# Second-layer finishing add moved from the Vector engine to GpSimd, and the start-up order of statistics, routing and transposes rearranged

A Trainium2 kernel in raw Bass, reviewed for correctness before it was run.

## The reference

~~~python
import numpy as np
import jax
import jax.numpy as jnp
def _softmax(x, axis=-1):
    return jax.nn.softmax(x, axis=axis)
def _gelu(x):
    return jax.nn.gelu(x, approximate=True)
def _silu(x):
    return jax.nn.silu(x)
def _sigmoid(x):
    return jax.nn.sigmoid(x)
def _layernorm(x, axis=-1, eps=1e-05):
    m = jnp.mean(x, axis=axis, keepdims=True)
    v = jnp.var(x, axis=axis, keepdims=True)
    return (x - m) / jnp.sqrt(v + eps)
def _scatter_add(tgt, idx, src, axis=0):
    return tgt.at[idx].add(src)
def _segment_sum(src, seg, n):
    return jax.ops.segment_sum(src, seg, n)
kernel_name = 'mk_macaron_d1_jaxref_r8_033e99'
def setup_inputs(seed: int=0):
    np.random.seed(seed)
    _w = jnp.asarray
    def _L0_attn_setup():
        import jax, jax.numpy as jnp
        import numpy as np
        D_MODEL = 128
        D_STATE = 16
        EXPAND = 2
        D_HEAD = 64
        D_CONV = 4
        FFN = 352
        NORMALIZE_BC = True
        D_INNER = EXPAND * D_MODEL
        N_HEADS = D_INNER // D_HEAD
        EPS = 1e-06
        def _rmsnorm(x, w):
            v = jnp.mean(x * x, axis=-1, keepdims=True)
            return x * jax.lax.rsqrt(v + EPS) * w
        def _mixer(x, in_proj_w, conv_w, conv_b, A_log, dt_bias, D, out_proj_w):
            b, l, _ = x.shape
            zxbcdt = x @ in_proj_w.T
            z, xBC, dt_raw = jnp.split(zxbcdt, [D_INNER, 2 * D_INNER + 2 * D_STATE], axis=-1)
            xp = jnp.pad(xBC, ((0, 0), (D_CONV - 1, 0), (0, 0)))
            y = conv_b + sum((xp[:, k:k + l, :] * conv_w[:, k] for k in range(D_CONV)))
            xBC = jax.nn.silu(y)
            u, Bm, Cm = jnp.split(xBC, [D_INNER, D_INNER + D_STATE], axis=-1)
            if NORMALIZE_BC:
                Bm = Bm / (jnp.linalg.norm(Bm, axis=-1, keepdims=True) + EPS)
                Cm = Cm / (jnp.linalg.norm(Cm, axis=-1, keepdims=True) + EPS)
            dt = jax.nn.softplus(dt_raw + dt_bias)
            A = jnp.exp(A_log)
            u = u.reshape(b, l, N_HEADS, D_HEAD)
            def step(carry, inp):
                w, ys = carry
                dt_t, B_t, C_t, u_t = inp
                S = 1.0 / (1.0 + dt_t[:, :, None] ** 2 * A[None])
                Sb = S[:, :, None, :]
                dtb = dt_t[:, :, None, None]
                Ab = A[None, :, None, :]
                Bu = B_t[:, None, None, :] * u_t[..., None]
                w = Sb * (w - dtb * Ab * ys + dtb * Bu)
                ys = ys + dtb * w
                o = jnp.einsum('bhdn,bn->bhd', ys, C_t)
                return ((w, ys), o)
            init = (jnp.zeros((b, N_HEADS, D_HEAD, D_STATE), x.dtype), jnp.zeros((b, N_HEADS, D_HEAD, D_STATE), x.dtype))
            xs = (dt.transpose(1, 0, 2), Bm.transpose(1, 0, 2), Cm.transpose(1, 0, 2), u.transpose(1, 0, 2, 3))
            _, ys = jax.lax.scan(step, init, xs)
            ys = ys.transpose(1, 0, 2, 3) + D[None, None, :, None] * u
            out = ys.reshape(b, l, D_INNER) * jax.nn.silu(z)
            return out @ out_proj_w.T
        key = jax.random.key(seed)
        ks = jax.random.split(key, 12)
        B, L = (4, 256)
        proj_dim = 2 * D_INNER + 2 * D_STATE + N_HEADS
        conv_ch = D_INNER + 2 * D_STATE
        s = lambda k, shape, sc: jax.random.normal(k, shape, jnp.float32) * sc
        return {'x': s(ks[0], (B, L, D_MODEL), 1.0), 'norm1_w': jnp.ones((D_MODEL,), jnp.float32), 'in_proj_w': s(ks[1], (proj_dim, D_MODEL), D_MODEL ** (-0.5)), 'conv_w': s(ks[2], (conv_ch, D_CONV), 0.3), 'conv_b': jnp.zeros((conv_ch,), jnp.float32), 'A_log': s(ks[3], (N_HEADS, D_STATE), 0.5), 'dt_bias': s(ks[4], (N_HEADS,), 0.5), 'D': s(ks[5], (N_HEADS,), 1.0), 'out_proj_w': s(ks[6], (D_MODEL, D_INNER), D_INNER ** (-0.5)), 'norm2_w': jnp.ones((D_MODEL,), jnp.float32), 'gate_w': s(ks[7], (FFN, D_MODEL), D_MODEL ** (-0.5)), 'up_w': s(ks[8], (FFN, D_MODEL), D_MODEL ** (-0.5)), 'down_w': s(ks[9], (D_MODEL, FFN), FFN ** (-0.5))}
    _L0_attn_in = _L0_attn_setup()
    def _L0_ffn_setup():
        import jax, jax.numpy as jnp
        import numpy as np
        D_MODEL = 128
        HIDDEN = 256
        N_EXPERTS = 8
        TOP_K = 2
        key = jax.random.key(seed)
        ks = jax.random.split(key, 9)
        s = 0.02
        x = jax.random.normal(ks[0], (4, 256, D_MODEL), dtype=jnp.float32)
        sw1 = jax.random.normal(ks[1], (D_MODEL, HIDDEN), dtype=jnp.float32) * s
        sw2 = jax.random.normal(ks[2], (D_MODEL, HIDDEN), dtype=jnp.float32) * s
        sw3 = jax.random.normal(ks[3], (HIDDEN, D_MODEL), dtype=jnp.float32) * s
        ew1 = jax.random.normal(ks[4], (N_EXPERTS, D_MODEL, HIDDEN), dtype=jnp.float32) * s
        ew2 = jax.random.normal(ks[5], (N_EXPERTS, D_MODEL, HIDDEN), dtype=jnp.float32) * s
        ew3 = jax.random.normal(ks[6], (N_EXPERTS, HIDDEN, D_MODEL), dtype=jnp.float32) * s
        rw = jax.random.normal(ks[7], (D_MODEL, N_EXPERTS), dtype=jnp.float32) * s
        rb = jax.random.normal(ks[8], (N_EXPERTS,), dtype=jnp.float32) * s
        return {'x': x, 'sw1': sw1, 'sw2': sw2, 'sw3': sw3, 'ew1': ew1, 'ew2': ew2, 'ew3': ew3, 'rw': rw, 'rb': rb}
    _L0_ffn_in = _L0_ffn_setup()
    _d = {'L0_attn_x': _L0_attn_in['x'], 'L0_attn_norm1_w': _L0_attn_in['norm1_w'], 'L0_attn_in_proj_w': _L0_attn_in['in_proj_w'], 'L0_attn_conv_w': _L0_attn_in['conv_w'], 'L0_attn_conv_b': _L0_attn_in['conv_b'], 'L0_attn_A_log': _L0_attn_in['A_log'], 'L0_attn_dt_bias': _L0_attn_in['dt_bias'], 'L0_attn_D': _L0_attn_in['D'], 'L0_attn_out_proj_w': _L0_attn_in['out_proj_w'], 'L0_attn_norm2_w': _L0_attn_in['norm2_w'], 'L0_attn_gate_w': _L0_attn_in['gate_w'], 'L0_attn_up_w': _L0_attn_in['up_w'], 'L0_attn_down_w': _L0_attn_in['down_w'], 'L0_ffn_sw1': _L0_ffn_in['sw1'], 'L0_ffn_sw2': _L0_ffn_in['sw2'], 'L0_ffn_sw3': _L0_ffn_in['sw3'], 'L0_ffn_ew1': _L0_ffn_in['ew1'], 'L0_ffn_ew2': _L0_ffn_in['ew2'], 'L0_ffn_ew3': _L0_ffn_in['ew3'], 'L0_ffn_rw': _L0_ffn_in['rw'], 'L0_ffn_rb': _L0_ffn_in['rb']}
    _x0 = _d['L0_attn_x']
    _d['L0_attn_x'] = jax.random.normal(jax.random.fold_in(jax.random.key(seed), 1), (4, 1024, 128), dtype=_x0.dtype)
    del _x0
    return _d
def reference(L0_attn_x, L0_attn_norm1_w, L0_attn_in_proj_w, L0_attn_conv_w, L0_attn_conv_b, L0_attn_A_log, L0_attn_dt_bias, L0_attn_D, L0_attn_out_proj_w, L0_attn_norm2_w, L0_attn_gate_w, L0_attn_up_w, L0_attn_down_w, L0_ffn_sw1, L0_ffn_sw2, L0_ffn_sw3, L0_ffn_ew1, L0_ffn_ew2, L0_ffn_ew3, L0_ffn_rw, L0_ffn_rb):
    def _L0_attn_ref(x, norm1_w, in_proj_w, conv_w, conv_b, A_log, dt_bias, D, out_proj_w, norm2_w, gate_w, up_w, down_w):
        import jax, jax.numpy as jnp
        import numpy as np
        D_MODEL = 128
        D_STATE = 16
        EXPAND = 2
        D_HEAD = 64
        D_CONV = 4
        FFN = 352
        NORMALIZE_BC = True
        D_INNER = EXPAND * D_MODEL
        N_HEADS = D_INNER // D_HEAD
        EPS = 1e-06
        def _rmsnorm(x, w):
            v = jnp.mean(x * x, axis=-1, keepdims=True)
            return x * jax.lax.rsqrt(v + EPS) * w
        def _mixer(x, in_proj_w, conv_w, conv_b, A_log, dt_bias, D, out_proj_w):
            b, l, _ = x.shape
            zxbcdt = x @ in_proj_w.T
            z, xBC, dt_raw = jnp.split(zxbcdt, [D_INNER, 2 * D_INNER + 2 * D_STATE], axis=-1)
            xp = jnp.pad(xBC, ((0, 0), (D_CONV - 1, 0), (0, 0)))
            y = conv_b + sum((xp[:, k:k + l, :] * conv_w[:, k] for k in range(D_CONV)))
            xBC = jax.nn.silu(y)
            u, Bm, Cm = jnp.split(xBC, [D_INNER, D_INNER + D_STATE], axis=-1)
            if NORMALIZE_BC:
                Bm = Bm / (jnp.linalg.norm(Bm, axis=-1, keepdims=True) + EPS)
                Cm = Cm / (jnp.linalg.norm(Cm, axis=-1, keepdims=True) + EPS)
            dt = jax.nn.softplus(dt_raw + dt_bias)
            A = jnp.exp(A_log)
            u = u.reshape(b, l, N_HEADS, D_HEAD)
            def step(carry, inp):
                w, ys = carry
                dt_t, B_t, C_t, u_t = inp
                S = 1.0 / (1.0 + dt_t[:, :, None] ** 2 * A[None])
                Sb = S[:, :, None, :]
                dtb = dt_t[:, :, None, None]
                Ab = A[None, :, None, :]
                Bu = B_t[:, None, None, :] * u_t[..., None]
                w = Sb * (w - dtb * Ab * ys + dtb * Bu)
                ys = ys + dtb * w
                o = jnp.einsum('bhdn,bn->bhd', ys, C_t)
                return ((w, ys), o)
            init = (jnp.zeros((b, N_HEADS, D_HEAD, D_STATE), x.dtype), jnp.zeros((b, N_HEADS, D_HEAD, D_STATE), x.dtype))
            xs = (dt.transpose(1, 0, 2), Bm.transpose(1, 0, 2), Cm.transpose(1, 0, 2), u.transpose(1, 0, 2, 3))
            _, ys = jax.lax.scan(step, init, xs)
            ys = ys.transpose(1, 0, 2, 3) + D[None, None, :, None] * u
            out = ys.reshape(b, l, D_INNER) * jax.nn.silu(z)
            return out @ out_proj_w.T
        h = x + _mixer(_rmsnorm(x, norm1_w), in_proj_w, conv_w, conv_b, A_log, dt_bias, D, out_proj_w)
        hn = _rmsnorm(h, norm2_w)
        ffn = jax.nn.silu(hn @ gate_w.T) * (hn @ up_w.T) @ down_w.T
        return h + ffn
    def _L0_ffn_ref(x, sw1, sw2, sw3, ew1, ew2, ew3, rw, rb):
        import jax, jax.numpy as jnp
        import numpy as np
        D_MODEL = 128
        HIDDEN = 256
        N_EXPERTS = 8
        TOP_K = 2
        shared = jnp.einsum('bth,hd->btd', jax.nn.silu(jnp.einsum('btd,dh->bth', x, sw1)) * jnp.einsum('btd,dh->bth', x, sw2), sw3)
        probs = jax.nn.softmax(jnp.einsum('btd,de->bte', x, rw) + rb, axis=-1)
        w, idx = jax.lax.top_k(probs, TOP_K)
        w = w / jnp.sum(w, axis=-1, keepdims=True)
        gates = jnp.sum(w[..., None] * jax.nn.one_hot(idx, N_EXPERTS, dtype=x.dtype), axis=-2)
        h = jax.nn.silu(jnp.einsum('btd,edh->beth', x, ew1)) * jnp.einsum('btd,edh->beth', x, ew2)
        eout = jnp.einsum('beth,ehd->betd', h, ew3)
        routed = jnp.einsum('betd,bte->btd', eout, gates)
        return shared + routed
    x = L0_attn_x
    x = x + 0.5 * _L0_ffn_ref(_layernorm(x, axis=-1), L0_ffn_sw1, L0_ffn_sw2, L0_ffn_sw3, L0_ffn_ew1, L0_ffn_ew2, L0_ffn_ew3, L0_ffn_rw, L0_ffn_rb)
    x = x + _L0_attn_ref(_layernorm(x, axis=-1), L0_attn_norm1_w, L0_attn_in_proj_w, L0_attn_conv_w, L0_attn_conv_b, L0_attn_A_log, L0_attn_dt_bias, L0_attn_D, L0_attn_out_proj_w, L0_attn_norm2_w, L0_attn_gate_w, L0_attn_up_w, L0_attn_down_w)
    x = x + 0.5 * _L0_ffn_ref(_layernorm(x, axis=-1), L0_ffn_sw1, L0_ffn_sw2, L0_ffn_sw3, L0_ffn_ew1, L0_ffn_ew2, L0_ffn_ew3, L0_ffn_rw, L0_ffn_rb)
    return x
_drawn_inputs = setup_inputs
def setup_inputs(seed=0):
    import zlib
    import numpy as np
    out = dict(_drawn_inputs(seed))
    spreads = {'L0_attn_norm1_w': (1.0, 0.2),
     'L0_attn_conv_b': (0.0, 0.313),
     'L0_attn_norm2_w': (1.0, 0.2)}
    factors = {'L0_attn_dt_bias': 5.687,
     'L0_ffn_sw1': 8.0,
     'L0_ffn_sw2': 8.0,
     'L0_ffn_sw3': 8.0,
     'L0_ffn_ew1': 8.0,
     'L0_ffn_ew2': 8.0,
     'L0_ffn_ew3': 8.0,
     'L0_ffn_rw': 8.0,
     'L0_ffn_rb': 8.0}
    for name, (base, spread) in spreads.items():
        noise = np.random.default_rng([zlib.crc32(name.encode()), seed]).standard_normal(out[name].shape)
        drawn = base * np.exp(spread * noise) if base else spread * noise
        out[name] = jnp.asarray(drawn.astype(out[name].dtype))
    for name, factor in factors.items():
        out[name] = (out[name] * factor).astype(out[name].dtype)
    return out
~~~

## The kernel before

This version passed the check below.

Parts that the change does not touch are left out, as marked.

~~~python
import numpy as np
import concourse.bass as bass
from concourse import mybir
from contextlib import ExitStack
F32 = mybir.dt.float32
F32R = mybir.dt.float32r
U32 = mybir.dt.uint32
I16 = mybir.dt.int16
BF16 = mybir.dt.bfloat16
ALU = mybir.AluOpType
ACT = mybir.ActivationFunctionType
P = 128
TOK = 4096
BT = 512
NB = TOK // BT
TT = BT // P
HID = 256
NE = 8
WIDE = 2 * P
NT = 2 * TOK // WIDE + NE - 1
STRIDE = TOK + WIDE
DUMMY = NE * STRIDE
ROW = P + 2
XIN = 4
YRING = 4
GROUP = 16
EARLY = 5
PACED = 3
BACK = (4, NB)
LATE = 2
AHEAD = NB - LATE
LN_EPS = 1e-5
NSEQ = 4
SEQ = TOK // NSEQ
SQ = SEQ // BT
DI = 256
NH = 4
DH = DI // NH
DS = 16
TAPS = 4
CH = 32
CT = P // CH
CB = BT // CH
FF = 352
FC = 3
RMS_EPS = 1e-6
IN_COLS = 2 * DI + 2 * DS + NH
ROUND = 1.5 * 2 ** 23
TWO_PI = 6.283185
LARGEST = 5e34
C_NORM1, C_NORM2, C_CONVB, C_CONVBC, C_ALOG, C_DTB, C_D, C_OFFC, C_OFFB, C_TAPBC = 0, 1, 2, 4, 5, 6, 7, 9, 10, 11
NCOL = 15
ARENA = 9219
# ... lines 54 to 71 left out
def macaron(nc, A, out):
    ctx = ExitStack()
    with ctx:
        def sb(name, shape, dt=F32):
            return ctx.enter_context(nc.sbuf_tensor(name, shape, dt))
        def ps(name, shape):
            return ctx.enter_context(nc.psum_tensor(name, shape, F32))
        def sem(name):
            return ctx.enter_context(nc.semaphore(name))
        xs = nc.dram_tensor("xs", [DUMMY + WIDE, ROW], F32, kind="Internal").ap()
        ys = nc.dram_tensor("ys", [2 * TOK, P], F32, kind="Internal").ap()
# ... lines 83 to 121 left out
        rows = sb("rows", [P, TOK // P, ROW])
        y_in = (rows.rearrange("p t c -> p (t c)")[:, 0:4 * TT * 2 * P].rearrange("p (r t c) -> p r t c", r=4, t=TT),
                arena[:, 0:NB * TT * 2 * P].rearrange("p (r t c) -> p r t c", r=NB, t=TT))
        xt = sb("xt", [P, 2, BT])
# ... lines 126 to 262 left out
        w_hi_ready = sem("w_hi_ready")
        w_lo_ready = sem("w_lo_ready")
        mv_ready = sem("mv_ready")
        rstd_ready = sem("rstd_ready")
        rows_ready = sem("rows_ready")
        xt_ps_ready = sem("xt_ps_ready")
        xt_ready = sem("xt_ready")
        logits_ps_ready = sem("logits_ps_ready")
        logits_read = sem("logits_read")
        rx_ps_ready = sem("rx_ps_ready")
        rx_ready = sem("rx_ready")
        gap_ready = sem("gap_ready")
        tanh_ready = sem("tanh_ready")
        chosen_ready = sem("chosen_ready")
        rank_ps_ready = sem("rank_ps_ready")
        rank_read = sem("rank_read")
        pos_ready = sem("pos_ready")
        a_ps_ready = sem("a_ps_ready")
        b_ps_ready = sem("b_ps_ready")
        silu_done = sem("silu_done")
        hid_done = sem("hid_done")
        down_ps_ready = sem("down_ps_ready")
        shared_added = sem("shared_added")
        pads_ready = sem("pads_ready")
        tiles_ready = sem("tiles_ready")
        which_ready = sem("which_ready")
        t_ps_ready = sem("t_ps_ready")
        hi_ready = sem("hi_ready")
        lo_ready = sem("lo_ready")
        dest_ready = sem("dest_ready")
        up_e_ps_ready = sem("up_e_ps_ready")
        silu_e_done = sem("silu_e_done")
        hid_e_done = sem("hid_e_done")
        hi_chosen = sem("hi_chosen")
        lo_chosen = sem("lo_chosen")
        y_ps_ready = sem("y_ps_ready")
        answer_ready = sem("answer_ready")
        combined = sem("combined")
        second_scaled = sem("second_scaled")
        own_dve = sem("own_dve")
        own_pool = sem("own_pool")
        wm_in = sem("wm_in")
        conv_in = sem("conv_in")
        col_in = sem("col_in")
        mixer_const = sem("mixer_const")
        mixer_const_act = sem("mixer_const_act")
        mixer_const_dve = sem("mixer_const_dve")
        features_clear = sem("features_clear")
        (amv_ready, arstd_ready, zn_ready, zt_ps_ready, zt_ready, bc_ps_ready, dt_ps_ready, silu_bc_done,
         bct_ps_ready, bc_n2_ready, bc_norm_ready, bcn_ready, rep_ps_ready, softplus_parts, dt_ready, theta_ready,
         inv_ready, decay_args_ready, decays_ready, angle_in_ready, turns_ready, phase_c_ready, phase_b_ready,
         sine_c_done, sine_b_done, cf_ready, cfs_ready, bf_ready, cfx_ready, tm_ps_ready, tm_ready, gram_ps_ready,
         gram_ready, ds_ps_ready, state_ready, o_ps_ready, y_ready, mix_ps_ready, hmv_ready, hr_ready, hn_ready,
         hnt_ps_ready, hnt_ready, gate_ps_ready, up_ps_ready, silu_g_done, hf_ready, ffn_ps_ready, mixer_done,
         dt_read, oy_ready, chunk_logs_ready, hb_ready, state_clear, own_act, own_dve_front, own_pool_pre,
         own_pool_refs) = (sem("m_" + n) for n in (
            "amv", "arstd", "zn", "zt_ps", "zt", "bc_ps", "dt_ps", "silu_bc", "bct_ps", "bc_n2", "bc_norm", "bcn",
            "rep_ps", "softplus", "dt", "theta", "inv", "decay_args", "decays", "angle_in", "turns", "phase_c",
            "phase_b", "sine_c", "sine_b", "cf", "cfs", "bf", "cfx", "tm_ps", "tm", "gram_ps", "gram", "ds_ps",
            "state", "o_ps", "y", "mix_ps", "hmv", "hr", "hn", "hnt_ps", "hnt", "gate_ps", "up_ps", "silu_g", "hf",
            "ffn_ps", "mixer_done", "dt_read", "oy", "chunk_logs", "hb", "state_clear", "own_act", "own_dve_front",
            "own_pool_pre", "own_pool_refs"))
        u_ps_ready, z_ps_ready, silu_u_done, silu_z_done = ([sem(f"m_{n}{k}") for k in range(2)] for n in ("u_ps", "z_ps", "silu_u", "silu_z"))
        (bc_raw_ready, bc_conv_ready, bc_rep_ready, logs_ready, h_added, rep_c_read, rep_b_read, mix_read) = (
            sem("m_" + n) for n in ("bc_raw", "bc_conv", "bc_rep", "logs", "h_added", "rep_c_read", "rep_b_read", "mix_read"))
        def xt_slot(turn):
            return xt_at[turn % 4 if turn < NB + AHEAD else turn % 2]
        def turn_of(ring, call, p):
            slot = p % ring
            return call * len(range(slot, NT, ring)) + p // ring
        def after(eng, semaphore, value):
            if not (isinstance(value, int) and value <= 0):
                eng.wait_ge(semaphore, value)
        def do(work, block, *which):
            if block:
                work(*block, *which)
        def early(block):
            return block if block and SQ * block[0] + block[1] < EARLY else None
        def not_last(block):
# ... lines 342 to 345 left out
        ROUTE_CONST = 9
        MIXER_CONST = 18
# ... lines 348 to 355 left out
        def _(sp):
# ... lines 357 to 366 left out
            for n in range(2):
                es = slice(4 * n, 4 * n + 4)
                sp.dma_start(w_raw[:, es, 0:HID], A["L0_ffn_ew1"][es].rearrange("e d h -> d e h")).then_inc(experts_in[n], 16)
                sp.dma_start(w_raw[:, es, HID:], A["L0_ffn_ew2"][es].rearrange("e d h -> d e h")).then_inc(experts_in[n], 16)
# ... lines 371 to 388 left out
            for call in range(2):
# ... lines 390 to 409 left out
                for n in range(NB):
                    if n >= ring:
                        sp.wait_ge(combined, call * NB + n - ring + 1)
                    sp.dma_start(y_in[call][:, n % ring, :, :], yv[n]).then_inc(block_in[n], 16)
            for n in range(NB):
                sp.wait_ge(combined, NB + n + 1)
                sp.dma_start(ov[:, n * TT:(n + 1) * TT, :], x[:, n * TT:(n + 1) * TT, :]).then_inc(out_stored, 16)
            sp.wait_ge(out_stored, 16 * NB)
# ... lines 418 to 446 left out
        def pool_mixer(pool, ffn_own):
# ... lines 448 to 520 left out
            def gated_output(b, q, i):
                n = SQ * b + q
                at = slice(2 * i * P, 2 * (i + 1) * P)
                pool.wait_ge(oy_ready, 2 * n + i + 1)
                pool.wait_ge(silu_z_done[0], n + 1)
# ... lines 526 to 537 left out
            def h_add(b, q):
                n = SQ * b + q
                pool.wait_ge(hmv_ready, n + 1)
                at = slice(n * TT, (n + 1) * TT)
                pool.tensor_tensor(x[:, at, :], x[:, at, :], hb, ALU.add).then_inc(h_added, 1)
            def dt_sum(b, q):
# ... lines 544 to 549 left out
            def route_rstd(b, q):
                n = SQ * b + q
                if n == 0:
                    pool_rows_again(pool)
                pool_rstd(pool, ffn_own, NB + n)
            def route_scatter(b, q, k):
                pool_scatter(pool, NB + SQ * b + q, (2 * k, 2 * k + 1))
# ... lines 557 to 576 left out
        def pool_route_const(pool):
# ... lines 578 to 589 left out
            pool.memset(fill[:, :, 0:P], 0.0).then_inc(route_const, 1)
            pool.memset(fill[:, :, P:P + 1], -1.0).then_inc(route_const, 1)
            pool.memset(fill[:, :, P + 1:P + 2], float(4 * TOK)).then_inc(route_const, 1)
            pool.memset(ones[:, :], 1.0).then_inc(rank_const, 1)
            pool.memset(earlier[:, :], 1.0).then_inc(rank_const, 1)
            pool.wait_ge(rank_const, 2)
            pool.affine_select(out=earlier[:, :], in_=earlier[:, :], compare_op=ALU.is_gt, fill=0.0, base=0,
                               pattern=[[1, P]], channel_multiplier=-1).then_inc(rank_const, 1)
        def pool_rstd(pool, own, turn, blocks=1):
            at = slice(turn % NB, turn % NB + blocks)
            pool.wait_ge(mv_ready, turn + blocks)
            own.step(pool.tensor_scalar(var_eps[:, at, :], mv[:, at, :, 1], LN_EPS, None, ALU.add))
            own.settle()
            pool.tensor_tensor(rstd[:, at, :], var_eps[:, at, :], minus_half[:, 0:blocks, :], ALU.pow).then_inc(rstd_ready, blocks)
        def pool_scatter(pool, turn, which=range(2 * TT)):
            n = turn % NB
            pool.wait_ge(pos_ready, turn + 1)
            for i in which:
                if NB <= turn < NB + PACED and i % 2 == 0:
                    pool.wait_ge(scattered, 16 * (turn * 2 * TT + i))
                pool.indirect_dma_start(xs, bass.IndirectOffsetOnAxis(pos[:, n, i:i + 1], 0),
                                        rows[:, n * TT + i % TT, :], None).then_inc(scattered, 16)
        def pool_rows_again(pool):
            pool.wait_ge(combined, NB)
            pool.iota(rows[:, :, P + 1].rearrange("p (n t) -> p n t", t=TT), pattern=[[2 * BT, NB], [2, TT]], base=0, channel_multiplier=2 * TT,
                      allow_small_or_imprecise_dtypes=True).then_inc(tokens_again, 1)
        def pool_answers(pool, call, p):
            pair = call * NT + p
            pool.wait_ge(dest_ready, pair + 1)
            pool.wait_ge(answer_ready, pair + 1)
            for j in range(2):
                i = 2 * p + j
                pool.indirect_dma_start(ys, bass.IndirectOffsetOnAxis(dest[:, i:i + 1], 0),
                                        y_out[:, p % YRING, j, :], None, bounds_check=2 * TOK - 1,
                                        oob_is_err=False).then_inc(y_stored[p % YRING], 16)
        def pool_ffn(pool, own, call):
            if call == 0:
                pool_rstd(pool, own, 0)
                pool_route_const(pool)
                pool_rstd(pool, own, 1)
                for n in range(NB):
                    pool_scatter(pool, n)
                    if n == 0:
                        pool_rstd(pool, own, 2, 2)
                    if n == 1:
                        pool_rstd(pool, own, 4, 4)
                pool_clear_features(pool)
                pool_mixer_const(pool)
            else:
                for n in range(EARLY, NB):
                    pool_scatter(pool, NB + n)
            for p in range(NT):
                pool_answers(pool, call, p)
        @block.gpsimd
        def _(pool):
            own = Own(pool, own_pool)
            pool.memset(ident[:, :], 0.0).then_inc(ident_ready, 1)
            pool.memset(minus_half[:, :, :], -0.5).then_inc(ident_ready, 1)
            pool.wait_ge(ident_ready, 2)
            pool.affine_select(out=ident[:, :], in_=ident[:, :], compare_op=ALU.not_equal, fill=1.0, base=0,
                               pattern=[[-1, P]], channel_multiplier=1).then_inc(ident_ready, 1)
            pool_ffn(pool, own, 0)
            pool_mixer(pool, own)
            pool_ffn(pool, own, 1)
        def act_mixer_const(act):
            act.wait_ge(conv_in, 32)
            act.activation(w_dt.rearrange("p (h c) -> p h c", h=NH),
                           columns_in[:, IN_COLS - NH:].rearrange("p (h a) -> p h a", a=1).broadcast_to([P, NH, 2 * DS]),
                           ACT.Copy).then_inc(mixer_const_act, 1)
            act.activation(w_bc[:, :], columns_in[:, 2 * DI:2 * DI + 2 * DS], ACT.Copy).then_inc(mixer_const_act, 1)
        def act_mixer(act):
            own = Own(act, own_act)
            def step(instruction):
                own.step(instruction)
                own.settle()
            def x_tile(b, q, t):
                return x[:, (b * SQ + q) * TT + t, :]
            def z_norm(b, q):
                n = SQ * b + q
                act.wait_ge(arstd_ready, n + 1)
                after(act, zt_ps_ready, n)
                for t in range(TT):
                    r = act.activation(zn[:, t, :], x_tile(b, q, t), ACT.Identity, bias=offset[:, n % 4, 0, t:t + 1],
                                       scale=azr[:, n % 4, t:t + 1])
                r.then_inc(zn_ready, 1)
            def h_start(b, q):
                n = SQ * b + q
                act.wait_ge(arstd_ready, n + 1)
                after(act, h_added, n)
                after(act, hn_ready, n)
                for t in range(TT):
                    r = act.activation(hb[:, t, :], x_tile(b, q, t), ACT.Identity, bias=offset[:, n % 4, 1, t:t + 1],
                                       scale=arstd[:, n % 4, t:t + 1])
                r.then_inc(hb_ready, 1)
            def zt_copy(b, q):
                n = SQ * b + q
                act.wait_ge(zt_ps_ready, n + 1)
                after(act, dt_ps_ready, n)
                after(act, bc_ps_ready, n)
                for k in range(2):
                    after(act, u_ps_ready[k], n)
                    after(act, z_ps_ready[k], n)
                halo = halo_zero[:, :] if q == 0 else zt[:, BT:]
                halo_own = Steps(act, zt_ready, 2, n)
# ... lines 694 to 782 left out
            def silu_gate(b, q, c):
                n = SQ * b + q
                rows = slice(0, min(P, FF - c * P))
                act.wait_ge(gate_ps_ready, FC * n + c + 1)
                after(act, ffn_ps_ready, n)
                act.activation(hf[rows, c, :], pb["gate"][c][rows], ACT.Silu).then_inc(silu_g_done, 1)
            def c_places(b, q):
# ... lines 790 to 793 left out
                for h in range(NH):
                    rows_of = slice(h * CH, (h + 1) * CH)
                    act.activation(cfx[rows_of].rearrange("p t (j h c) -> p t j h c", j=CT, h=NH)[:, :, :, h, :],
                                   t6[q][rows_of].rearrange("p (t j c) -> p t j c", t=TT, j=CT), ACT.Copy).then_inc(cfx_ready, 1)
# ... lines 798 to 881 left out
        def act_finish(act, n):
            act.wait_ge(block_in[n], 16 * 3)
            for t in range(TT):
                second = y_in[1][:, n, t, P:2 * P]
                r = act.activation(second, second, ACT.Copy, scale=share[:, 1, n * TT + t:n * TT + t + 1])
            r.then_inc(second_scaled, 1)
        def act_ffn(act):
            act_xt(act, 0)
# ... lines 890 to 955 left out
        def dve_mixer(dve, combine, ffn_own):
# ... lines 957 to 972 left out
            def stats_of(b, q):
                n = SQ * b + q
                dve.wait_ge(combined, n + 1)
                for t in range(TT):
                    r = dve.bn_stats(astats[:, t, :], x[:, n * TT + t, :])
# ... lines 978 to 1097 left out
            def outputs(b, q, i):
                n = SQ * b + q
                dve.wait_ge(o_ps_ready, TT * n + 2 * i + 2)
                for k in range(2):
                    dve.wait_ge(silu_u_done[k], n + 1)
                at = slice(2 * i * P, 2 * (i + 1) * P)
                for k in range(2):
                    r = dve.scalar_tensor_tensor(us[:, q, k, at], us[:, q, k, at], col[:, C_D + k:C_D + k + 1],
# ... lines 1106 to 1122 left out
            def ffn_hidden(b, q, c):
                n = SQ * b + q
                rows = slice(0, min(P, FF - c * P))
                dve.wait_ge(up_ps_ready, FC * n + c + 1)
                dve.wait_ge(silu_g_done, FC * n + c + 1)
# ... lines 1128 to 1134 left out
            def route_stats(b, q):
                n = SQ * b + q
                dve.wait_ge(mixer_done, n + 1)
                dve_stats(dve, ffn_own, NB + n)
            def route_rows(b, q):
                dve_norm(dve, NB + SQ * b + q)
            def route_choice(b, q):
                dve_route(dve, ffn_own, NB + SQ * b + q, pb["rl"])
            def route_places(b, q):
                dve_places(dve, ffn_own, NB + SQ * b + q, pb["rk"])
            def body(at):
                do(b_between, at(-4))
# ... lines 1147 to 1178 left out
        def dve_w_lo(dve, e):
            dve.wait_ge(w_hi_ready, e + 1)
            dve.tensor_tensor(up_lo[:, e, :], w_raw[:, e, :], up_hi[:, e, :].bitcast(F32), ALU.subtract).then_inc(w_lo_ready, 1)
        def block_tiles(n):
            return slice(n * TT, (n + 1) * TT)
        def dve_stats(dve, own, turn):
            for t in range(TT):
                r = dve.bn_stats(stats[:, turn % NB, t, :], x[:, turn % NB * TT + t, :])
# ... lines 1187 to 1201 left out
        def dve_route(dve, own, turn, answers=ps_r):
# ... lines 1203 to 1214 left out
            own.step(r)
            dve.tensor_tensor(gap[:, block_tiles(n)], top[:, :, 0], top[:, :, 1], ALU.subtract).then_inc(gap_ready, 1)
            own.settle()
            own.step(dve.tensor_copy(top_f[:, :, :], top_i[:, :, 0:2]))
            own.step(dve.tensor_copy(rows[:, block_tiles(n), P], top_i[:, :, 0]))
            own.settle()
            shape = [P, 2, TT, NE]
# ... lines 1222 to 1226 left out
            dve.tensor_tensor(chosen[:, turn % 2, :], hot[:, turn % 2, 0, :], hot[:, turn % 2, 1, :],
                              ALU.add).then_inc(chosen_ready, 1)
        def dve_places(dve, own, turn, answers=ps_k):
            n = turn % NB
            dve.wait_ge(rank_ps_ready, turn + 1)
# ... lines 1232 to 1276 left out
        def dve_shared(dve, turn):
            n = turn % NB
            dve.wait_ge(down_ps_ready, turn + 1)
            dve.tensor_tensor(x[:, block_tiles(n), :], x[:, block_tiles(n), :],
                              ps_d.rearrange("p (t d) -> p t d", t=TT), ALU.add).then_inc(shared_added, 1)
        def dve_gates(dve, own, call):
            dve.wait_ge(tanh_ready, call + 1)
            own.step(dve.tensor_scalar(share[:, 0, :], gap_tanh[:, :], 0.25, 0.25, ALU.mult, ALU.add))
            own.step(dve.tensor_scalar(share[:, 1, :], gap_tanh[:, :], -0.25, 0.25, ALU.mult, ALU.add))
        def dve_split(dve, call, p):
            turn = call * NT + p
            dve.wait_ge(hi_ready, turn + 1)
            dve.tensor_tensor(xt_lo[:, p % 2, :], ps_tiles(p), xt_hi[:, p % 2, :].bitcast(F32),
                              ALU.subtract).then_inc(lo_ready, 1)
            dve.wait_ge(tile_in[p % XIN], 16 * (turn_of(XIN, call, p) + 1))
            dve.scalar_tensor_tensor(dest[:, 2 * p:2 * p + 2], x_tiles[:, p % XIN, :, P], tile_e[:, p:p + 1],
                                     x_tiles[:, p % XIN, :, P + 1], ALU.not_equal, ALU.add).then_inc(dest_ready, 1)
        def dve_choose(dve, call, p, which):
            turn = call * NT + p
            if p >= 2:
                dve.wait_ge(up_e_ps_ready, turn - 1)
            dve.tensor_copy(up_now[:, p % 2, 1, :],
                            up_lo[:, bass.ds(which[p], 1), :].rearrange("p a h -> p (a h)")).then_inc(lo_chosen, 1)
        def dve_hid_e(dve, call, p):
            turn = call * NT + p
            dve.wait_ge(silu_e_done, turn + 1)
            if p >= 4:
                dve.wait_ge(y_ps_ready, turn - 3)
            dve.tensor_tensor(hid_e(p), silu_a[:, p % 2, :], ps_pair[p % 2][:, 1, :], ALU.mult).then_inc(hid_e_done, 1)
        def dve_answer(dve, call, p):
            dve.wait_ge(y_ps_ready, call * NT + p + 1)
            if p >= YRING:
                dve.wait_ge(y_stored[p % YRING], 32 * turn_of(YRING, call, p))
            dve.tensor_copy(y_out[:, p % YRING, :, :], ps_answers(p).rearrange("p (j d) -> p j d", j=2)).then_inc(answer_ready, 1)
        def dve_combine(dve, own, call, n):
            dve.wait_ge(block_in[n], 16 * (call + 2))
            for k in range(2):
                for t in range(TT):
                    at = n * TT + t
                    r = dve.scalar_tensor_tensor(x[:, at, :], y_in[call][:, n % BACK[call], t, k * P:(k + 1) * P], share[:, k, at:at + 1],
                                                 x[:, at, :], ALU.mult, ALU.add)
                if k == 0:
                    own.step(r)
                    own.settle()
            r.then_inc(combined, 1)
        def dve_finish(dve, own, n):
            dve.wait_ge(block_in[n], 16 * 3)
            for t in range(TT):
                at = n * TT + t
                r = dve.scalar_tensor_tensor(x[:, at, :], y_in[1][:, n, t, 0:P], share[:, 0, at:at + 1], x[:, at, :], ALU.mult, ALU.add)
            own.step(r)
            own.settle()
            dve.wait_ge(second_scaled, n + 1)
            dve.tensor_tensor(x[:, block_tiles(n), :], x[:, block_tiles(n), :], y_in[1][:, n, :, P:2 * P], ALU.add).then_inc(combined, 1)
        def dve_ffn(dve, own):
            def arrived(n):
                dve.wait_ge(block_in[n], 16)
            arrived(0)
            dve_stats(dve, own, 0)
            dve_norm(dve, 0)
            arrived(1)
            dve_stats(dve, own, 1)
            dve.wait_ge(small_in, 32)
            dve.wait_ge(route_const, ROUTE_CONST)
            dve_route(dve, own, 0)
            dve_norm(dve, 1)
            dve_places(dve, own, 0)
            for m in (2, 3):
                arrived(m)
                dve_stats(dve, own, m)
            dve_route(dve, own, 1)
            arrived(4)
            dve_stats(dve, own, 4)
            dve_places(dve, own, 1)
            for m in range(5, NB):
                arrived(m)
                dve_stats(dve, own, m)
            dve_norm(dve, 2)
            dve_w_lo(dve, 0)
            for n in range(1, NB + 2):
                if n + 2 < NB:
                    dve_norm(dve, n + 2)
                if n + 1 < NB:
                    dve_route(dve, own, n + 1)
                if n <= NB:
                    dve_hid(dve, n - 1, 0)
                if n + 1 < NB:
                    dve_places(dve, own, n + 1)
                if n + 2 == NB:
                    dve_tiles(dve, own, 0)
                if n <= NB:
                    dve_hid(dve, n - 1, 1)
                if n >= 2:
                    dve_shared(dve, n - 2)
                if n < NB:
                    dve_w_lo(dve, n)
            dve_mixer_const(dve)
            dve_experts(dve, own, 0)
        def dve_ffn_again(dve, own):
            dve.wait_ge(mixer_done, NB)
            for n in range(AHEAD + 1):
                if n < AHEAD:
                    dve_hid(dve, NB + n, 0)
                if 1 <= n <= NB - EARLY:
                    dve_places(dve, own, NB + EARLY + n - 1)
                if n < AHEAD:
                    dve_hid(dve, NB + n, 1)
                if n == 0:
                    dve_norm(dve, NB + NB - 1)
# ... lines 1386 to 1390 left out
                    dve_tiles(dve, own, 1)
            dve_experts(dve, own, 1)
        def dve_late(dve, n):
            for k in range(2):
                if n < NB:
                    dve_hid(dve, NB + n, k)
            if n > AHEAD:
                dve_shared(dve, NB + n - 1)
        def dve_experts(dve, own, call):
            dve.wait_ge(which_ready, call + 1)
            which = which_table(mybir.EngineType.DVE, 0)
            dve.wait_ge(w_lo_ready, NE)
            dve_choose(dve, call, 0, which)
            dve_choose(dve, call, 1, which)
            dve_gates(dve, own, call)
            dve_split(dve, call, 0)
            dve_split(dve, call, 1)
            for p in range(-1, NT):
                if p + 1 < NT:
                    dve_hid_e(dve, call, p + 1)
                if p >= 0:
                    dve_answer(dve, call, p)
                if p + 3 < NT:
                    dve_split(dve, call, p + 3)
                if 2 <= p + 3 < NT:
                    if (p + 3) % GROUP == 0:
                        which += which_table(mybir.EngineType.DVE, p + 3)
                    dve_choose(dve, call, p + 3, which)
            own.settle()
        @block.vector
        def _(dve):
            own = Own(dve, own_dve)
            dve_ffn(dve, own)
            dve_mixer(dve, lambda n: dve_combine(dve, own, 0, n), own)
            dve_ffn_again(dve, own)
            dve_late(dve, AHEAD)
            for n in range(NB):
                if AHEAD + n < NB:
                    dve_late(dve, AHEAD + n + 1)
                dve_finish(dve, own, n)
        def pe_mixer_const(pe):
            pe.wait_ge(mixer_const, MIXER_CONST)
            pe.wait_ge(mixer_const_dve, 1)
            pe.wait_ge(mixer_const_act, 2)
            pe.wait_ge(wm_in, 96)
        def pe_mixer(pe):
            def transposes(target, source):
                for t in range(TT):
                    r = pe.transpose(target[:, t * P:(t + 1) * P], source(t), ident[:, :])
                return r
            def projected(target, weights, taps):
                for k in range(taps):
                    shift = k if taps > 1 else TAPS - 1
                    r = pe.matmul(target, weights(k), zt[:, shift:shift + BT], start=(k == 0), stop=(k == taps - 1))
                return r
            def z_features(b, q):
                n = SQ * b + q
                pe.wait_ge(zn_ready, n + 1)
                after(pe, zt_ready, 2 * (n - 1) + 2)
                after(pe, gram_ready, TT * (n - 2) + 1)
                transposes(pb["zt"], lambda t: zn[:, t, :]).then_inc(zt_ps_ready, 1)
            def project_dt(b, q):
                n = SQ * b + q
                pe.wait_ge(zt_ready, 2 * n + 2)
                after(pe, silu_u_done[1], n)
                after(pe, state_ready, TT * (n - 2) + 1)
                projected(pb["dt"], lambda tap: w_dt, 1).then_inc(dt_ps_ready, 1)
            def project_u(b, q, k):
                n = SQ * b + q
                pe.wait_ge(zt_ready, 2 * n + 2)
                if k == 0:
                    after(pe, silu_u_done[0], n)
                    after(pe, state_ready, TT * (n - 2) + 2)
                    after(pe, hnt_ready, n - 2)
                if k == 1:
                    after(pe, dt_read, n + 1)
                    after(pe, rep_c_read, n)
                projected(pb["u"][k], lambda tap: w_tap[:, tap, k * P:(k + 1) * P], TAPS).then_inc(u_ps_ready[k], 1)
            def project_z(b, q, k):
# ... lines 1470 to 1559 left out
            def outputs(b, q, k):
# ... lines 1561 to 1575 left out
                for p in range(2):
                    at = slice(p * 2 * P + (k % 2) * P, p * 2 * P + (k % 2 + 1) * P)
                    pe.matmul(pb["o"][:, at], state[:, k % 2, p * P:(p + 1) * P], cfs[:, q, k * P:(k + 1) * P],
                              start=True, stop=False)
# ... lines 1580 to 1584 left out
            def out_project(b, q):
# ... lines 1586 to 1589 left out
                for t in range(TT):
                    at = slice(t * P, (t + 1) * P)
                    for k in range(2):
                        r = pe.matmul(pb["mix"][:, at], zs[:, q, k, at], w_out[:, k, :], start=(k == 0), stop=(k == 1))
# ... lines 1594 to 1621 left out
            def down(b, q):
# ... lines 1623 to 1627 left out
                for t in range(TT):
                    at = slice(t * P, (t + 1) * P)
                    for c in range(FC):
                        m = min(P, FF - c * P)
# ... lines 1632 to 1683 left out
            in_order(body)
        def pe_xt(pe, turn):
            pe.wait_ge(rows_ready, turn + 1)
            after(pe, xt_ready, turn)
# ... lines 1688 to 1733 left out
        def pe_tiles_t(pe, call, p):
            turn = call * NT + p
            if p >= 2:
                pe.wait_ge(lo_ready, turn - 1)
            pe.wait_ge(tile_in[p % XIN], 16 * (turn_of(XIN, call, p) + 1))
            for j in range(2):
                r = pe.transpose(ps_tiles(p)[:, j * P:(j + 1) * P], x_tiles[:, p % XIN, j, 0:P], ident[:, :])
            r.then_inc(t_ps_ready, 1)
        def pe_up_e(pe, call, p):
            turn = call * NT + p
            pe.wait_ge(lo_ready, turn + 1)
            pe.wait_ge(hi_chosen, turn + 1)
            pe.wait_ge(lo_chosen, turn + 1)
            if p >= 2:
                pe.wait_ge(hid_e_done, turn - 1)
            for c in range(4):
                mine = slice(c * P, (c + 1) * P)
                hi, lo = up_now[:, p % 2, 0, mine], up_now[:, p % 2, 1, mine]
                target = ps_pair[p % 2][:, c // 2, c % 2 * WIDE:(c % 2 + 1) * WIDE]
                pe.matmul(target, hi, xt_hi[:, p % 2, :], start=True, stop=False)
                pe.matmul(target, hi, xt_lo[:, p % 2, :], start=False, stop=False)
                r = pe.matmul(target, lo, xt_hi[:, p % 2, :], start=False, stop=True)
            r.then_inc(up_e_ps_ready, 1)
        def pe_down_e(pe, call, p, which):
            turn = call * NT + p
            pe.wait_ge(hid_e_done, turn + 1)
            if p >= 2:
                pe.wait_ge(answer_ready, turn - 1)
            for j in range(2):
                for k in range(2):
                    at = k * WIDE + j * P
                    r = pe.matmul(ps_answers(p)[:, j * P:(j + 1) * P], hid_e(p)[:, at:at + P],
                                  w_down_e[:, bass.ds(which[p], 1), k, :].rearrange("p a d -> p (a d)"),
                                  start=(k == 0), stop=(k == 1))
            r.then_inc(y_ps_ready, 1)
        def pe_ffn(pe):
            pe_xt(pe, 0)
            pe.wait_ge(small_in, 32)
            pe_logits(pe, 0)
            pe_xt(pe, 1)
            pe.wait_ge(rank_const, 3)
            pe_rank(pe, 0)
            for n in range(NB + 1):
                if n + 1 < NB:
                    pe_logits(pe, n + 1)
                if n == 1:
                    pe.wait_ge(shared_in, 48)
                    pe.wait_ge(shared_down_ready, 1)
                if n:
                    pe_up(pe, n - 1, 0)
                if n + 1 < NB:
                    pe.wait_ge(rank_read, n + 1)
                    pe_rank(pe, n + 1)
                if n + 2 < NB:
                    pe_xt(pe, n + 2)
                if n:
                    pe_up(pe, n - 1, 1)
                if n >= 2:
                    pe_down(pe, n - 2)
            pe_down(pe, NB - 1)
            pe_experts(pe, 0)
        def pe_ffn_again(pe):
            pe.wait_ge(mixer_done, NB)
            pe.wait_ge(rank_read, NB + EARLY)
            pe_xt(pe, NB)
            pe_xt(pe, NB + 1)
            for n in range(AHEAD + 1):
                late = EARLY + n
                if n < AHEAD:
                    pe_up(pe, NB + n, 0)
                if late < NB:
                    pe.wait_ge(xt_ready, NB + n + 2)
                    pe_route_xt(pe, late, ps_t)
                if 0 <= n - 1 < NB - EARLY:
                    pe.wait_ge(rank_read, NB + late - 1)
                    pe_rank(pe, NB + late - 1)
                if n < AHEAD:
                    pe_up(pe, NB + n, 1)
                if late < NB:
                    pe.wait_ge(logits_read, NB + late)
                    pe_route_logits(pe, late, ps_r)
                if n + 2 < AHEAD:
                    if late < NB:
                        pe.wait_ge(rx_ready, late + 1)
                    pe_xt(pe, NB + n + 2)
                if n:
                    pe_down(pe, NB + n - 1)
            pe_experts(pe, 1)
        def pe_late(pe):
            pe.wait_ge(answer_ready, 2 * NT)
            pe_xt(pe, NB + AHEAD)
            pe_xt(pe, NB + AHEAD + 1)
            for n in range(AHEAD, NB + 1):
                for k in range(2):
                    if n < NB:
                        pe_up(pe, NB + n, k)
                if n + 2 < NB:
                    pe_xt(pe, NB + n + 2)
                if n > AHEAD:
                    pe_down(pe, NB + n - 1)
# ... lines 1834 to 1859 left out
_OUT_SHAPE = (NSEQ, SEQ, P)
def kernel(**inputs):
# ... lines 1862 to 1865 left out
    A = {n: nc.dram_tensor("in_" + n, a.shape, mybir.dt.from_np(a.dtype), kind="ExternalInput").ap()
         for n, a in arrays.items()}
    out = nc.dram_tensor("out", _OUT_SHAPE, F32, kind="ExternalOutput").ap()
# ... lines 1869 to 1871 left out
def laid_out(inputs):
# ... lines 1873 to 1886 left out
    col[:, C_CONVBC] = np.tile(m["conv_b"][DI:], TT)
    col[:, C_TAPBC:C_TAPBC + TAPS] = np.tile(m["conv_w"][DI:], (TT, 1))
# ... lines 1889 to 1897 left out
~~~

## The change

The last residual update of each block is split. VectorE adds the first expert's share, ScalarE scales the second as before, and GpSimd now performs the final add and releases the block for storing, so VectorE need not stall between its two adds. At start-up the statistics of blocks 1 to 3 are taken together, so that one GpSimd pass yields their three reciprocal deviations. Block 0 is routed and ranked before TensorE transposes block 1, which lets the first scatter leave earlier.

~~~diff
--- before.py
+++ after.py
@@ -298,8 +298,9 @@
         y_ps_ready = sem("y_ps_ready")
         answer_ready = sem("answer_ready")
         combined = sem("combined")
         second_scaled = sem("second_scaled")
+        first_added = sem("first_added")
         own_dve = sem("own_dve")
         own_pool = sem("own_pool")
         wm_in = sem("wm_in")
         conv_in = sem("conv_in")
@@ -625,13 +626,11 @@
         def pool_ffn(pool, own, call):
             if call == 0:
                 pool_rstd(pool, own, 0)
                 pool_route_const(pool)
-                pool_rstd(pool, own, 1)
+                pool_rstd(pool, own, 1, 3)
                 for n in range(NB):
                     pool_scatter(pool, n)
-                    if n == 0:
-                        pool_rstd(pool, own, 2, 2)
                     if n == 1:
                         pool_rstd(pool, own, 4, 4)
                 pool_clear_features(pool)
                 pool_mixer_const(pool)
@@ -639,8 +638,13 @@
                 for n in range(EARLY, NB):
                     pool_scatter(pool, NB + n)
             for p in range(NT):
                 pool_answers(pool, call, p)
+        def pool_finish(pool, n):
+            pool.wait_ge(first_added, n + 1)
+            pool.wait_ge(second_scaled, n + 1)
+            at = slice(n * TT, (n + 1) * TT)
+            pool.tensor_tensor(x[:, at, :], x[:, at, :], y_in[1][:, n, :, P:2 * P], ALU.add).then_inc(combined, 1)
         @block.gpsimd
         def _(pool):
             own = Own(pool, own_pool)
             pool.memset(ident[:, :], 0.0).then_inc(ident_ready, 1)
@@ -650,8 +654,10 @@
                                pattern=[[-1, P]], channel_multiplier=1).then_inc(ident_ready, 1)
             pool_ffn(pool, own, 0)
             pool_mixer(pool, own)
             pool_ffn(pool, own, 1)
+            for n in range(NB):
+                pool_finish(pool, n)
         def act_mixer_const(act):
             act.wait_ge(conv_in, 32)
             act.activation(w_dt.rearrange("p (h c) -> p h c", h=NH),
                            columns_in[:, IN_COLS - NH:].rearrange("p (h a) -> p h a", a=1).broadcast_to([P, NH, 2 * DS]),
@@ -1318,33 +1324,28 @@
                 if k == 0:
                     own.step(r)
                     own.settle()
             r.then_inc(combined, 1)
-        def dve_finish(dve, own, n):
+        def dve_finish(dve, n):
             dve.wait_ge(block_in[n], 16 * 3)
             for t in range(TT):
                 at = n * TT + t
                 r = dve.scalar_tensor_tensor(x[:, at, :], y_in[1][:, n, t, 0:P], share[:, 0, at:at + 1], x[:, at, :], ALU.mult, ALU.add)
-            own.step(r)
-            own.settle()
-            dve.wait_ge(second_scaled, n + 1)
-            dve.tensor_tensor(x[:, block_tiles(n), :], x[:, block_tiles(n), :], y_in[1][:, n, :, P:2 * P], ALU.add).then_inc(combined, 1)
+            r.then_inc(first_added, 1)
         def dve_ffn(dve, own):
             def arrived(n):
                 dve.wait_ge(block_in[n], 16)
             arrived(0)
             dve_stats(dve, own, 0)
             dve_norm(dve, 0)
-            arrived(1)
-            dve_stats(dve, own, 1)
+            for m in (1, 2, 3):
+                arrived(m)
+                dve_stats(dve, own, m)
             dve.wait_ge(small_in, 32)
             dve.wait_ge(route_const, ROUTE_CONST)
             dve_route(dve, own, 0)
+            dve_places(dve, own, 0)
             dve_norm(dve, 1)
-            dve_places(dve, own, 0)
-            for m in (2, 3):
-                arrived(m)
-                dve_stats(dve, own, m)
             dve_route(dve, own, 1)
             arrived(4)
             dve_stats(dve, own, 4)
             dve_places(dve, own, 1)
@@ -1426,9 +1427,9 @@
             dve_late(dve, AHEAD)
             for n in range(NB):
                 if AHEAD + n < NB:
                     dve_late(dve, AHEAD + n + 1)
-                dve_finish(dve, own, n)
+                dve_finish(dve, n)
         def pe_mixer_const(pe):
             pe.wait_ge(mixer_const, MIXER_CONST)
             pe.wait_ge(mixer_const_dve, 1)
             pe.wait_ge(mixer_const_act, 2)
@@ -1769,11 +1770,11 @@
         def pe_ffn(pe):
             pe_xt(pe, 0)
             pe.wait_ge(small_in, 32)
             pe_logits(pe, 0)
-            pe_xt(pe, 1)
             pe.wait_ge(rank_const, 3)
             pe_rank(pe, 0)
+            pe_xt(pe, 1)
             for n in range(NB + 1):
                 if n + 1 < NB:
                     pe_logits(pe, n + 1)
                 if n == 1:
~~~

## The check

The check is the build for the chip, then a run in the instruction-level simulator with its race detector on. The run must end, and the outputs must be finite and agree with the reference within bounds. The ways it can end:

A. it passes
B. a data race: two accesses to the same memory (SBUF, PSUM or DRAM) that nothing orders, a PSUM bank conflict among them
C. a semaphore race: a wait that different increments can meet, or an increment or clear that is not ordered with a wait and can change what the wait sees
D. deadlock or hang: instructions wait on each other for ever, whether the build finds the cycle, the simulator stops, or the run times out
E. NaN or inf turns up in an output or on the way
F. wrong values: finite, but they differ from the reference by more than the check allows
G. a read of memory that was never written or still holds another tile's data, or an access out of bounds
H. the build refuses the kernel: no space, an operand or instruction that the hardware rules do not allow, or a check of the builder such as low-precision accumulation
I. the chip stops the program with an error

## The review, before the run

**Start-up order, deadlock.** GpSimd runs `pool_rstd(0)`, `pool_route_const`, then `pool_rstd(pool, own, 1, 3)`, which waits for `mv_ready` >= 4. VectorE produces stats 1 to 3 before it waits for `route_const`, and needs only `rstd_ready` >= 1 before that. There is no cycle, provided the omitted SP code issues loads 1 to 3 without waiting for routing.

`rstd_ready` goes 1, 4, 8 and still covers every `dve_norm`. `minus_half[:, 0:3, :]` fits, because four blocks are already used elsewhere.

**TensorE against VectorE.** TensorE runs logits 0, rank 0, xt 1, logits 1. VectorE runs route 0, places 0, norm 1, route 1. From VectorE, rank 0 needs only `chosen_ready` 1, and xt 1 needs norm 1, which follows places 0. The orders agree.

Route 1 waits for logits 1, which depends on norm 1. Everything places 0 wrote is therefore complete by then, even though the settles of stats 2 and 3 no longer lie between. PSUM overlap only shrinks, since logits 1 now comes after places 0.

**`combined`.** VectorE makes the first 8 increments and GpSimd the next 8. GpSimd passed `pool.wait_ge(combined, NB)` in `pool_rows_again`, so the two sets are ordered. SP waits for `NB + n + 1`, which only `pool_finish(n)` can meet. One more semaphore should fit within the 256 on the core, of which some are reserved.

**`pool_finish`.** It reads `x` after `first_added` and the scaled half after `second_scaled`. Each increment sits on the last of four in-order instructions, a pattern used throughout the kernel. Blocks are disjoint, both operands are in SBUF, and the shapes are [128, 4, 128]. The answer DMAs it depends on are issued earlier in GpSimd order. The arithmetic is unchanged.

**Least trusted place: `dve_finish` without its settle.** The old body had `own.step(r)` and `own.settle()`. Besides ordering its own two adds, the settle in each block made VectorE wait for all its earlier writes. VectorE now waits only for `block_in[n]`.

With AHEAD = 6 the tail runs `dve_late(6)`, `dve_late(7)`, finish 0, `dve_late(8)`, finish 1, and then finish 2 to 7.

- Blocks 0 to 5 get their shared expert before `dve_experts`, which ends in `own.settle()`. They are safe.
- Block 6 is written by `dve_shared(NB + 6)` inside `dve_late(7)`. The next `pe_down` reuses `ps_d`, so it must wait for `shared_added`. `dve_shared(NB + 7)` then waits for `down_ps_ready`. That orders block 6 before finish 6.
- Block 7 is written by `dve_shared(NB + 7)` inside `dve_late(8)`. Finish 7 reads and rewrites `x[:, 28:32, :]`. Between them lie finish 1 to 6, whose only waits are on `block_in[1..6]`, and finish 7 itself waits only for `block_in[7]`.

Those loads depend on the stored answers, and in the second call `ring` is NB, so they never wait on `combined`. Nothing visible waits for the last `shared_added`. The settle in finish 1 used to close this gap, and no remaining wait does.

The Trainium skill's VectorE page says program order does not make a same-engine read-after-write safe. It also notes that one intervening op hid the staleness on silicon, so about 24 intervening ops would probably give right values. A detector that orders by semaphores would still see an unordered write and read.

The kernel itself follows that discipline. `dve_combine` settles between `k` = 0 and `k` = 1 although other tiles' ops lie between, and `stats_of` waits for `combined`, which VectorE itself raised. The remaining doubt is whether the detector forgives distance on one engine.

Chances: A 36%, B 54%, C 3%, D 3%, E 0.5%, F 1.5%, G 0.5%, H 1%, I 0.5%.

Forecast: B

## The result

The version failed with a data race.

~~~text
RaceCondition: Single-core race (core 0)
READ(x) without proper synchronization with prior op WRITE(x) which is DVE instruction #1628, but this READ is only synchronized with DVE instructions through #1623.
Prior Instruction I-8978 : DVE TensorTensor wait:S[down_ps_ready]>=16 out=[dt.float32@x_set+3584:[[4096, 128], [1, 512]]] in=[dt.float32@x_set+3584:[[4096, 128], [1, 512]], dt.float32@ps_go_set:[[1024, 128], [1, 512]]] op=AluOpType.add  update:S[shared_added]++1
Current Instruction I-9010 : DVE TensorScalarPtr wait:S[block_in7]>=48 out=[dt.float32@x_set+3584:[[4096, 128], [1, 128]]] in=[dt.float32@arena_set+7168:[[9219, 128], [1, 128]], dt.float32@share_set+28:[[64, 128], [1, 1]], dt.float32@x_set+3584:[[4096, 128], [1, 128]]] op0=AluOpType.mult reverse0=False op1=AluOpType.add reverse1=False apply_transpose=False is_tensor_scalar_addr=False is_scalar_tensor_tensor=True is_tensor_tensor_scan=False negate_second_output=False 
~~~

## The repair

A later version passed the same check. Against the failing version:

~~~diff
--- before.py
+++ after.py
@@ -1321,18 +1321,19 @@
                     at = n * TT + t
                     r = dve.scalar_tensor_tensor(x[:, at, :], y_in[call][:, n % BACK[call], t, k * P:(k + 1) * P], share[:, k, at:at + 1],
                                                  x[:, at, :], ALU.mult, ALU.add)
                 if k == 0:
                     own.step(r)
                     own.settle()
             r.then_inc(combined, 1)
         def dve_finish(dve, n):
             dve.wait_ge(block_in[n], 16 * 3)
+            dve.wait_ge(shared_added, NB + n + 1)
             for t in range(TT):
                 at = n * TT + t
                 r = dve.scalar_tensor_tensor(x[:, at, :], y_in[1][:, n, t, 0:P], share[:, 0, at:at + 1], x[:, at, :], ALU.mult, ALU.add)
             r.then_inc(first_added, 1)
         def dve_ffn(dve, own):
             def arrived(n):
                 dve.wait_ge(block_in[n], 16)
             arrived(0)
             dve_stats(dve, own, 0)
~~~

## Why

**The fault.** The change removed `own.step(r)` and `own.settle()` from `dve_finish`. Besides ordering that function's own two adds, these lines made VectorE wait for everything it had issued before. One earlier write depended on that.

**Which instructions.** The prior instruction waits for `down_ps_ready` >= 16. `dve_shared` waits for `turn + 1`, so this is turn 15, which is `NB + 7`, writing block 7 of `x`. Block 7 is tiles 28 to 31, and 28 × 128 = 3584, the offset in the message. The current instruction waits for `block_in7` >= 48 and touches 128 elements from the same offset. It is the first trip (t = 0) of `dve_finish(7)`.

**Order on VectorE.** With AHEAD = 6 the tail runs as follows:

- `dve_late(6)`
- `dve_late(7)`, ending in `dve_shared` of turn 14
- finish 0, four operations
- `dve_late(8)`, which is only `dve_shared` of turn 15
- finish 1 to 6, 24 operations
- finish 7

After the shared add of turn 15, VectorE waits only on `block_in[1]` to `block_in[7]`. Those loads depend on stored expert answers. In this call `ring` appears to be NB, as `BACK` and the shape of `y_in[1]` suggest, so the loads would not wait on `combined`. None of these waits tells VectorE that its last shared add has completed.

**The numbers in the message.** The write is #1628 and the proven limit is #1623. Counting back from turn 15's add gives four operations of finish 0 (#1627 to #1624), then turn 14's add at #1623. This assumes that only engine instructions are numbered.

It fits the remaining chain. TensorE must see turn 14's `shared_added` before it overwrites `ps_d`, and VectorE then waits for the resulting `down_ps_ready` >= 16. The wait inside `pe_down` lies in lines left out, so this link is inferred.

The same chain explains why finish 6 passed. Blocks 0 to 5 are covered by the `own.settle()` that ends `dve_experts`.

**Before the change.** In finish 1, `own.step(r)` marked an operation issued after turn 15's add, and `own.settle()` waited for it. The settles of finish 2 to 6 did so again. The write was ordered as a side effect.

**The repair.** Its only line is `dve.wait_ge(shared_added, NB + n + 1)`. At n = 7 it waits for 16, which only the increment attached to turn 15's add can supply. The wait names the actual producer, so it is a cure and not a way to silence the check.

It cannot deadlock at n = 6 or 7, because both adds stand earlier on the same engine. For n = 0 to 6 the message and the chain above indicate that the order already existed, so those waits add uniformity. A wait at n = 7 alone should be enough (not run).

**What is not involved.** The repair leaves `pool_finish`, the widened `pool_rstd(pool, own, 1, 3)` and the start-up reordering as they were, and the repaired version passed. None of these is at fault under this check.

**Not settled.** The run stopped on this report and gave no output values, so it does not show whether block 7 would have come out wrong.

## On a chip

The checker objects to a missing order, and no run on a chip is shown. The Trainium skill's page "VectorE: DVE Perf Modes" says program order on one engine does not make a read after a write safe, but it also measured that one intervening operation removed the staleness. Here 24 operations lie between, so harm is unlikely, though nothing shown guarantees it.

## The review in hindsight

The review forecast B and named the exact place. The deciding step was to ask what else the removed settle had ordered, and then to list the writers of `x` block by block: blocks 0 to 5 closed by the settle in `dve_experts`, block 6 by the reuse of `ps_d`, and block 7 by nothing. Its sentence "Nothing visible waits for the last `shared_added`" is the fault, and the repair adds that wait.

Its claim that block 6 was covered rested on a wait inside `pe_down`, in lines left out. The limit #1623 in the message agrees with it.

The 36% left for a pass came from one stated doubt, whether the detector forgives distance on one engine. The run settles that doubt: 24 operations in between did not count as order.

## What to carry to other kernels

When a change removes a self-wait on an engine, list every earlier write of that engine that the wait also covered, not only the pair of instructions beside it. Follow each one to its next reader and name the semaphore that now orders them, paying attention to the last trip, where no later trip's back-pressure supplies the order. Here the race detector counted neither program order nor 24 operations in between as synchronization on one engine. A wait on the producer's own semaphore is the direct replacement.
